# A change to a kernel

A Trainium2 kernel in raw Bass. Each change is traced through the code before it is run; then its result is given, and at the end why.

## The inputs

From the reference program:

~~~python
kernel_name = 'mk_flamingo_gated_d1_seqx_r8_84c938'
~~~

The reference program's inputs, by name, type and shape:

~~~text
x: float32 [32, 128, 128]
ctx_1024: float32 [32, 128, 128]
g_xattn: float32 [1]
g_ffn: float32 [1]
L0_xattn_W_qkv: float32 [128, 384]
L0_xattn_b_qkv: float32 [384]
L0_xattn_W_out: float32 [128, 128]
L0_xattn_b_out: float32 [128]
L0_ffn_Wg: float32 [128, 8]
L0_ffn_W1: float32 [8, 128, 512]
L0_ffn_b1: float32 [8, 512]
L0_ffn_W2: float32 [8, 512, 128]
L0_ffn_b2: float32 [8, 128]
~~~

## The kernel

This version passes the check below. Parts that the changes do not touch are left out, as marked.

~~~python
from contextlib import ExitStack
import concourse.bass as bass
from concourse import mybir
F32 = mybir.dt.float32
BF16 = mybir.dt.bfloat16
U32 = mybir.dt.uint32
ALU = mybir.AluOpType
ACT = mybir.ActivationFunctionType
AX = mybir.AxisListType
P = 128
GB = 4
BODY = 8
EPS = 1e-5
Q_PARTS = (0, 0, 0, 1, 1, 2)
K_PARTS = (0, 1, 2, 0, 1, 0)
REC = 2 * P + 2
def flamingo_kernel(nc, x, ctx_in, g_xattn, g_ffn, w_qkv, b_qkv, w_out, b_out, wg, w1, b1, w2, b2, consts, out):
    B, L, D = x.shape
    E, _, F = w1.shape
    T = B * L
    CAP = -(-T // E)
    HEADS = 16
    HD = D // HEADS
    HV = 32
    SCALE = float(HD) ** -0.5
    NG = B // GB
    GT = GB * L
    SLOTS = len(Q_PARTS)
    KR = SLOTS * HD
    KM = KR + 2
    FC = F // P
    ET = CAP // P
    NONE = 2 * T
    LOOP0, LOOP1 = BODY, B - BODY
    FIRST, LAST = -8, 4 * (NG - 1) + 11
    assert L == P and D == P and CAP == 4 * P and F == 4 * P and E == 8
    with ExitStack() as ctx:
        def sb(name, shape, dt=F32):
            return ctx.enter_context(nc.sbuf_tensor(name, shape, dt))
        def ps(name):
            return ctx.enter_context(nc.psum_tensor(name, [P, 2, 512], F32))
        def sem(name):
            return ctx.enter_context(nc.semaphore(name))
        def sem2(name):
            return [sem(name + "0"), sem(name + "1")]
        rec_dram = nc.dram_tensor("rec_dram", (T, REC), F32).ap()
        S = ps("S")
        TS = ps("TS")
        O = ps("O")
        X = ps("X")
# ... lines 51 to 54 left out
        ident_b = sb("ident_b", [P, P], BF16)
# ... lines 56 to 75 left out
        c_sb = [sb(f"c_sb{i}", [P, GB, D]) for i in range(2)]
        cT = [sb(f"cT{i}", [P, GT]) for i in range(2)]
        xn = sb("xn", [P, GB, D])
        xnT = sb("xnT", [P, GT])
# ... lines 80 to 84 left out
        parts = [[sb(f"parts_{s}{i}", [P, 3, GT], BF16) for i in range(2)] for s in "qk"]
        qp = [sb(f"qp{i}", [P, HEADS, GT], BF16) for i in range(2)]
        kp = [sb(f"kp{i}", [P, HEADS, GT], BF16) for i in range(2)]
        vals = [sb(f"vals{i}", [P, GB, HEADS, HV]) for i in range(2)]
        ones_row = sb("ones_row", [2 * HEADS, GT], BF16)
        oraw = [sb(f"oraw{i}", [P, 4 * L]) for i in range(2)]
        negm = [sb(f"negm{i}", [P, HEADS]) for i in range(2)]
        mpart = [sb(f"mpart{i}", [P, 2, HEADS], BF16) for i in range(2)]
        mrow = [sb(f"mrow{i}", [2 * HEADS, P], BF16) for i in range(2)]
        prob = [sb(f"prob{i}", [P, HEADS * L]) for i in range(2)]
        rl = sb("rl", [P, HEADS])
        on = [sb(f"on{i}", [P, D]) for i in range(2)]
        onT = [sb(f"onT{i}", [P, L]) for i in range(2)]
        st2 = sb("st2", [P, GB, 6])
        mv2 = sb("mv2", [P, GB, 2])
        rs2 = sb("rs2", [P, 4, GB])
        rec = [sb(f"rec{i}", [P, GB, REC]) for i in range(2)]
        xn2T = sb("xn2T", [P, GT])
        lgs = sb("lgs", [P, GB, E])
        lmax = sb("lmax", [P, GB])
# ... lines 105 to 136 left out
        x1_out, sent = sem("x1_out"), sem2("sent")
        p_cT, p_xT, p_q, p_k, p_v = sem("p_cT"), sem("p_xT"), sem("p_q"), sem("p_k"), sem("p_v")
        g_zero = sem("g_zero")
        v_ones, g_vals = sem("v_ones"), sem("g_vals")
        p_back, a_O, s_ones = sem("p_back"), sem("a_O"), sem("s_ones")
        p_S, p_m, p_T, p_O, p_oT, p_at = sem("p_S"), sem("p_m"), sem("p_T"), sem("p_O"), sem("p_oT"), sem("p_at")
        p_nT, p_lg, p_pos = sem("p_nT"), sem("p_lg"), sem("p_pos")
        a_cT, a_xT, a_q, a_k, a_m = sem("a_cT"), sem("a_xT"), sem("a_q"), sem("a_k"), sem("a_m")
        a_exp, a_oT, a_nT, a_lexp = sem("a_exp"), sem("a_oT"), sem("a_nT"), sem("a_lexp")
        v_st1, v_mv1, v_xn, v_v, v_red, v_m1, v_m = (sem("v_st1"), sem("v_mv1"), sem("v_xn"), sem("v_v"), sem("v_red"),
                                                     sem("v_m1"), sem("v_m"))
        v_rl, v_on, v_x1, v_st2, v_mv2, a_xn2 = sem("v_rl"), sem("v_on"), sem("v_x1"), sem("v_st2"), sem("v_mv2"), sem("a_xn2")
        v_lg, v_ldif, v_route, v_mask, v_pos, v_place, v_slot = (sem("v_lg"), sem("v_ldif"), sem("v_route"), sem("v_mask"),
                                                                sem("v_pos"), sem("v_place"), sem("v_slot"))
        g_e1, g_rs1, g_e2, g_rs2, g_xb, g_spl, g_q, g_k = (sem("g_e1"), sem("g_rs1"), sem("g_e2"), sem("g_rs2"), sem("g_xb"),
                                                           sem("g_spl"), sem("g_q"), sem("g_k"))
        g_fence, a_qf, a_kf = sem("g_fence"), sem("a_qf"), sem("a_kf")
# ... lines 154 to 156 left out
        a_eT, a_H, v_H, v_yb, v_gate2, v_tok, v_fin = (sem("a_eT"), sem("a_H"), sem("v_H"), sem("v_yb"), sem("v_gate2"),
                                                       sem("v_tok"), sem("v_fin"))
        x_v = x.rearrange("b p d -> p b d")
        out_v = out.rearrange("b p d -> p b d")
        out_rows = out.rearrange("b p d -> (b p) d")
        ctx_v = ctx_in.rearrange("b p d -> p b d")
        rec_v = rec_dram.rearrange("(e t p) c -> e p t c", t=ET, p=P)
        def per_batch(v, r, per=1):
            return v if r is None else r * (per * BODY) + v
        def per_group(v, r, per=1):
            return v if r is None else r * (per * BODY // GB) + v
        def is_batch(n):
            return 0 <= n < B
        def is_group(g):
            return 0 <= g < NG
        BATCH_TASKS = ("m", "at", "back", "oT")
        def x_tasks(c):
            j, g = c % GB, c // GB
            first = {0: ("v", g), 2: ("cT", g + 2), 3: ("k", g + 2)}.get(j)
            third = {2: ("lg", g - 2), 3: ("pos", g - 2)}.get(j)
            second = {1: ("nT", g - 2), 2: ("xT", g + 2), 3: ("q", g + 2)}.get(j)
            bank0 = [("m", c - 1), ("at", c - 5), second]
            bank1 = [first, ("back", c - 4), third, ("oT", c - 4)]
            ok = lambda t: t is not None and (is_batch(t[1]) if t[0] in BATCH_TASKS else is_group(t[1]))
            return [[t for t in bank0 if ok(t)], [t for t in bank1 if ok(t)]]
        before = {}
        for bank in range(2):
            last = None
            for c in range(FIRST, LAST + 1):
                for t in x_tasks(c)[bank]:
                    before[t] = last
                    last = t
        emptied = {"v": v_v, "cT": a_cT, "k": a_kf, "lg": v_lg, "pos": v_pos, "nT": a_nT, "xT": a_xT, "q": a_qf,
                   "m": a_m, "at": v_x1, "back": v_on, "oT": a_oT}
        def bank_free(eng, name, idx, r):
            t = before[(name, idx)]
            if t is not None:
                step = per_batch if t[0] in BATCH_TASKS else per_group
                eng.wait_ge(emptied[t[0]], step(t[1] + 1, r))
        def run_steps(step_fn, eng):
            for c in range(FIRST, LOOP0):
                step_fn(c, None)
            with eng.Fori(0, (LOOP1 - LOOP0) // BODY) as r:
                for c in range(LOOP0, LOOP0 + BODY):
                    step_fn(c, r)
            for c in range(LOOP1, LAST + 1):
                step_fn(c, None)
        block = ctx.enter_context(nc.Block())
        @block.sync
        def _(sp):
# ... lines 207 to 214 left out
            def moved(view, offset):
                return view if offset is None else bass.AP(view.tensor, offset, view.ap)
            def load_w1(e, at):
                sp.dma_start(w1s[e % 2][:], moved(w1[e % 2], at)).then_inc(w1_in[e % 2], 16)
            def load_w2(e, at):
                sp.dma_start(w2s[e % 2][:], moved(w2[e % 2].rearrange("(f p) n -> p f n", p=P), at)).then_inc(w2_in[e % 2], 16)
            scratch = sp.alloc_register("ready")
            def ready(*values):
                for v in values:
                    if not isinstance(v, int):
                        sp.reg_mov(scratch, v)
            def late_loads():
                sp.dma_start(x_sb[:, GB:2 * GB, :], x_v[:, GB:2 * GB, :]).then_inc(x_in[1], 16)
                sp.dma_start(bv[:], b_qkv[2 * D:3 * D].rearrange("(a n) -> a n", a=1).broadcast_to([P, D])).then_inc(s_late, 16)
                sp.dma_start(bout[:], b_out.rearrange("(a n) -> a n", a=1).broadcast_to([P, D])).then_inc(s_late, 16)
                sp.dma_start(wout[:], w_out).then_inc(s_late, 16)
                sp.dma_start(wg_sb[:], wg).then_inc(s_late, 16)
            def step(c, r):
                j, g = c % GB, c // GB
                loads, stores = j == 0 and is_group(g + 2), j == 0 and is_group(g - 2)
                if j == 0:
                    ready(per_batch(c, r), per_group(g + 1, r), per_batch(GB * (g - 2) + GB, r))
                if is_batch(c - 1):
                    sp.wait_ge(a_m, per_batch(c, r))
                if loads and g + 2 >= 2:
                    sp.wait_ge(p_cT, per_group(g + 1, r))
                if is_batch(c - 1):
                    n, p = c - 1, (c - 1) % 2
                    G = n // GB
                    t0 = (n % GB) * L
                    sp.dma_start(qp[G % 2][KR:KM, :, t0:t0 + L], mrow[p][:]).then_inc(m_in[p], 16)
                if loads:
                    sp.dma_start(c_sb[g % 2][:], ctx_v[:, bass.ds(per_group((g + 2) * GB, r, GB), GB), :]).then_inc(c_in[g % 2], 16)
                if stores:
                    sp.wait_ge(v_x1, per_batch(GB * (g - 2) + GB, r))
                    sl = bass.ds(per_group((g - 2) * GB, r, GB), GB)
                    sp.dma_start(out_v[:, sl, :], rec[g % 2][:, :, D:2 * D]).then_inc(x1_out, 16)
                if is_group(g + 1) and j in (2, 3):
                    H, p = g + 1, (g + 1) % 2
                    if j == 2:
                        ready(per_batch(4 * (GB * H - 5) + 4, r, 4), per_group(H + 1, r))
                        if H >= 2:
                            sp.wait_ge(p_T, per_batch(4 * (GB * H - 5) + 4, r, 4))
                        sp.wait_ge(g_k, per_group(H + 1, r))
                        sp.wait_ge(a_k, per_group(H + 1, r))
                    pieces = [("k", s) for s in range(SLOTS)] + [("q", s) for s in range(SLOTS)]
                    for side, s in (pieces[:8] if j == 2 else pieces[8:]):
                        if (side, s) == ("q", 0):
                            sp.wait_ge(g_q, per_group(H + 1, r))
                            sp.wait_ge(a_q, per_group(H + 1, r))
                        dst = (kp if side == "k" else qp)[p][s * HD:(s + 1) * HD, :, :]
                        src = parts[side == "k"][p][:, (K_PARTS if side == "k" else Q_PARTS)[s], :]
                        sp.dma_start(dst, src).then_inc((k_in if side == "k" else q_in)[p], 16)
                if c == -8:
                    late_loads()
                if c == 0:
                    sp.dma_start(x_sb[:, 2 * GB:, :], x_v[:, 2 * GB:, :]).then_inc(x_in[2], 16)
                if c == -1:
                    sp.wait_ge(v_ones, 1)
                    for i in range(2):
                        sp.dma_start(kp[i][KR:KM, :, :], ones_row[:]).then_inc(s_ones, 16)
                if c == 2:
                    for e in range(2):
                        load_w1(e, None)
                        load_w2(e, None)
                    sp.dma_start(b1_all[:], b1.rearrange("e (f p) -> p e f", p=P),
                                 allow_slow_non_contiguous=True).then_inc(b12_in, 16)
                    sp.dma_start(b2_all[:], b2.rearrange("(a e) n -> a (e n)", a=1).broadcast_to([P, E * D])).then_inc(b12_in, 16)
            run_steps(step, sp)
            def load_xe(e, at):
                sp.dma_start(xe[e % 2][:], moved(rec_v[e % 2][:, :, 0:D], at)).then_inc(xe_in[e % 2], 16)
            def load_xr(e, at):
                sp.dma_start(xr[e % 2][:], moved(rec_v[e % 2][:, :, D:REC], at)).then_inc(xr_in[e % 2], 16)
            for p in range(2):
                sp.wait_ge(sent[p], 16 + 16 * GB * (NG // 2))
# ... lines 290 to 308 left out
            for p in range(2):
                sp.wait_ge(fin_out[p], 16 * ET * (E // 2))
        @block.tensor
        def _(pe):
            def group_task(name, idx, r):
                bank_free(pe, name, idx, r)
                if name == "cT":
                    pe.wait_ge(c_in[idx % 2], per_group(16 * (idx // 2) + 16, r, 8))
                    if idx == 0:
                        pe.wait_ge(s_cst, 16)
                    for k in range(GB):
                        mm = nc.tensor.transpose(X[:, 1, k * L:(k + 1) * L], c_sb[idx % 2][:, k, :], ident)
                    mm.then_inc(p_cT, 1)
                elif name == "xT":
                    pe.wait_ge(v_xn, per_group(idx + 1, r))
                    for k in range(GB):
                        mm = nc.tensor.transpose(X[:, 0, k * L:(k + 1) * L], xn[:, k, :], ident)
                    mm.then_inc(p_xT, 1)
                elif name == "k":
                    pe.wait_ge(a_cT, per_group(idx + 1, r))
                    if idx == 0:
                        pe.wait_ge(s_vset, 1)
                    nc.tensor.matmul(X[:, 1, :], wk_dh[:], cT[idx % 2][:], start=True, stop=True).then_inc(p_k, 1)
                elif name == "q":
                    pe.wait_ge(a_xT, per_group(idx + 1, r))
                    nc.tensor.matmul(X[:, 0, :], wq_dh[:], xnT[:], start=True, stop=True).then_inc(p_q, 1)
                elif name == "v":
                    for k in range(GB):
                        mm = nc.tensor.matmul(X[:, 1, k * L:(k + 1) * L], cT[idx % 2][:, k * L:(k + 1) * L],
                                              wqkv[:, 2 * D:3 * D], start=True, stop=True)
                    mm.then_inc(p_v, 1)
                elif name == "nT":
                    pe.wait_ge(a_xn2, per_group(idx + 1, r))
                    for k in range(GB):
                        mm = nc.tensor.transpose(X[:, 0, k * L:(k + 1) * L], rec[idx % 2][:, k, 0:D], ident)
                    mm.then_inc(p_nT, 1)
                elif name == "lg":
                    pe.wait_ge(a_nT, per_group(idx + 1, r))
                    for k in range(GB):
                        mm = nc.tensor.matmul(X[:, 1, k * E:(k + 1) * E], xn2T[:, k * L:(k + 1) * L], wg_sb[:],
                                              start=True, stop=True)
                    mm.then_inc(p_lg, 1)
                elif name == "pos":
                    pe.wait_ge(v_mask, per_group(idx + 1, r))
                    for k in range(GB):
                        o = X[:, 1, k * E:(k + 1) * E]
                        nc.tensor.matmul(o, before_b[:], mask[:, k, :], start=True, stop=False)
                        for k2 in range(k):
                            nc.tensor.matmul(o, ones_b[:], mask[:, k2, :], start=False, stop=False)
                        mm = nc.tensor.matmul(o, ones_b[:], seen[:], start=False, stop=True)
                    mm.then_inc(p_pos, 1)
            def scores(n, q, r):
                G, t0 = n // GB, (n % GB) * L
                if q == 0 and n % GB == 0:
                    pe.wait_ge(q_in[G % 2], per_group(96 * (G // 2) + 96, r, 48))
                    pe.wait_ge(k_in[G % 2], per_group(96 * (G // 2) + 96, r, 48))
                if 4 * n + q >= 2:
                    pe.wait_ge(v_red, per_batch(4 * n + q - 1, r, 4))
                for h in range(4 * q, 4 * q + 4):
                    o = (h % 4) * L
                    mm = nc.tensor.matmul(S[:, q % 2, o:o + L], qp[G % 2][0:KR, h, t0:t0 + L],
                                          kp[G % 2][0:KR, h, t0:t0 + L], start=True, stop=True)
                mm.then_inc(p_S, 1)
            def shifted(n, q, r):
                G, t0 = n // GB, (n % GB) * L
                if q == 0:
                    if n == 0:
                        pe.wait_ge(s_ones, 32)
                    pe.wait_ge(m_in[n % 2], per_batch(16 * (n // 2) + 16, r, 8))
                if 4 * n + q >= 2:
                    pe.wait_ge(a_exp, per_batch(4 * n + q - 1, r, 4))
                for h in range(4 * q, 4 * q + 4):
                    o = (h % 4) * L
                    mm = nc.tensor.matmul(TS[:, q % 2, o:o + L], kp[G % 2][0:KM, h, t0:t0 + L],
                                          qp[G % 2][0:KM, h, t0:t0 + L], start=True, stop=True)
                mm.then_inc(p_T, 1)
            def values(n, q, r):
                G, k = n // GB, n % GB
                pe.wait_ge(a_exp, per_batch(4 * n + q + 1, r, 4))
                if q == 0:
                    if k == 0:
                        pe.wait_ge(v_v, per_group(G + 1, r))
                    if n >= 2:
                        pe.wait_ge(a_O, per_batch(n - 1, r))
                for h in range(4 * q, 4 * q + 4):
                    i = h % 4
                    mm = nc.tensor.matmul(O[i * HV:(i + 1) * HV, n % 2, q * L:(q + 1) * L], vals[G % 2][:, k, h, :],
                                          prob[n % 2][:, h * L:(h + 1) * L], start=True, stop=True)
                if q == 3:
                    mm.then_inc(p_O, 1)
            def step(c, r):
                todo = x_tasks(c)
                groups = [t for bank in todo for t in bank if t[0] not in BATCH_TASKS]
                at_q = {0: [t for t in groups if t[0] in ("v", "cT", "k")], 1: [],
                        2: [t for t in groups if t[0] in ("lg", "pos", "nT", "xT", "q")], 3: []}
                for q in range(4):
                    if is_batch(c):
                        scores(c, q, r)
                    if is_batch(c - 2):
                        shifted(c - 2, q, r)
                    if q == 1 and is_batch(c - 1):
                        bank_free(pe, "m", c - 1, r)
                        pe.wait_ge(v_m, per_batch(c, r))
                        nc.tensor.transpose(X[:, 0, 0:P // 2].bitcast(BF16)[0:2 * HEADS, :],
                                            mpart[(c - 1) % 2][:].rearrange("p j h -> p (j h)"), ident_b[:]).then_inc(p_m, 1)
                    for t in at_q[q]:
                        group_task(t[0], t[1], r)
                    if q == 1 and is_batch(c - 5):
                        bank_free(pe, "at", c - 5, r)
                        pe.wait_ge(a_oT, per_batch(c - 4, r))
                        nc.tensor.matmul(X[:, 0, 0:D], onT[(c - 5) % 2][:], wout_g[:], start=True, stop=True).then_inc(p_at, 1)
                    if q == 1 and is_batch(c - 4):
                        bank_free(pe, "back", c - 4, r)
                        pe.wait_ge(a_O, per_batch(c - 3, r))
                        for i in range(4):
                            mm = nc.tensor.transpose(X[:, 1, i * L:(i + 1) * L], oraw[c % 2][:, i * L:(i + 1) * L], ident)
                        mm.then_inc(p_back, 1)
                    if q == 3 and is_batch(c - 4):
                        bank_free(pe, "oT", c - 4, r)
                        pe.wait_ge(v_on, per_batch(c - 3, r))
                        nc.tensor.transpose(X[:, 1, 0:L], on[c % 2][:], ident).then_inc(p_oT, 1)
                    if is_batch(c - 3):
                        values(c - 3, q, r)
            run_steps(step, pe)
            def two(v, r, per=1):
                return v if r is None else r * (2 * per) + v
            def turn(e, r):
                pe.wait_ge(xe_in[e % 2], two(16 * (e // 2) + 16, r, 8))
                if e >= 2:
                    pe.wait_ge(a_eT, two(e - 1, r))
                for t in range(ET):
                    mm = nc.tensor.transpose(S[:, e % 2, t * P:(t + 1) * P], xe[e % 2][:, t, 0:D], ident)
                mm.then_inc(p_eT, 1)
            def hidden(e, r):
                pe.wait_ge(a_eT, two(e + 1, r))
                pe.wait_ge(w1_in[e % 2], two(16 * (e // 2) + 16, r, 8))
                for f in range(FC):
                    if e >= 1:
                        pe.wait_ge(a_H if f % 2 == 0 else v_H, two(2 * (e - 1) + f // 2 + 1, r, 2))
                    bank = (TS if f % 2 == 0 else O)[:, f // 2, :]
                    nc.tensor.matmul(bank, w1s[e % 2][:, f * P:(f + 1) * P], xeT[e % 2][:], start=True, stop=True).then_inc(p_H, 1)
            def outputs(e, r):
                pe.wait_ge(a_H, two(2 * e + 2, r, 2))
                pe.wait_ge(v_H, two(2 * e + 2, r, 2))
                pe.wait_ge(w2_in[e % 2], two(16 * (e // 2) + 16, r, 8))
                if e >= 2:
                    pe.wait_ge(v_yb, two(e - 1, r))
                for t in range(ET):
                    for f in range(FC):
                        mm = nc.tensor.matmul(X[:, e % 2, t * P:(t + 1) * P], hid[e % 2][:, f, t * P:(t + 1) * P],
                                              w2s[e % 2][:, f, :], start=(f == 0), stop=(f == FC - 1))
                mm.then_inc(p_Y, 1)
# ... lines 461 to 478 left out
        def _(act):
            def proj(side, H, r):
                act.wait_ge((p_q, p_k)[side], per_group(H + 1, r))
                if H >= 1:
                    act.wait_ge((g_q, g_k)[side], per_group(H, r))
                bias = bq_s[:, 0:1] if side == 0 else bqk[:, 1:2]
                nc.scalar.activation(full[side][:], X[:, side, :], ACT.Identity, bias=bias,
                                     scale=(SCALE, 1.0)[side]).then_inc((a_qf, a_kf)[side], 1)
            def first_part(side, H, r):
                act.wait_ge((a_qf, a_kf)[side], per_group(H + 1, r))
                if H >= 2:
                    act.wait_ge((q_in, k_in)[side][H % 2], per_group(96 * (H // 2), r, 48))
                nc.scalar.activation(parts[side][H % 2][:, 0, :], full[side][:], ACT.Copy).then_inc((a_q, a_k)[side], 1)
            def exps(n, q, r):
                act.wait_ge(p_T, per_batch(4 * n + q + 1, r, 4))
                if n >= 2:
                    if q == 0:
                        act.wait_ge(p_O, per_batch(n - 1, r))
                nc.scalar.activation(prob[n % 2][:, q * 512:(q + 1) * 512], TS[:, q % 2, :], ACT.Exp).then_inc(a_exp, 1)
            def step(c, r):
                j, g = c % GB, c // GB
                if is_batch(c - 4):
                    n = c - 4
                    act.wait_ge(p_O, per_batch(n + 1, r))
                    if n >= 2:
                        act.wait_ge(p_back, per_batch(n - 1, r))
                    nc.scalar.activation(oraw[n % 2][:], O[:, n % 2, :], ACT.Copy).then_inc(a_O, 1)
                if is_batch(c - 2):
                    exps(c - 2, 0, r)
                if j == 1 and is_group(g - 2):
                    G = g - 2
                    act.wait_ge(g_rs2, per_group(G + 1, r))
                    for k in range(GB):
                        ins = nc.scalar.activation(rec[G % 2][:, k, 0:D], rec[G % 2][:, k, D:2 * D], ACT.Identity,
                                                   bias=rs2[:, 3, k:k + 1], scale=rs2[:, 1, k:k + 1])
                    ins.then_inc(a_xn2, 1)
                if j == 2 and is_group(g + 2):
                    H = g + 2
                    act.wait_ge(p_cT, per_group(H + 1, r))
                    if H >= 2:
                        act.wait_ge(p_v, per_group(H - 1, r))
                    nc.scalar.activation(cT[H % 2][:], X[:, 1, :], ACT.Copy).then_inc(a_cT, 1)
                if j == 3 and is_group(g + 2):
                    proj(1, g + 2, r)
                if is_batch(c - 1):
                    n = c - 1
                    act.wait_ge(p_m, per_batch(n + 1, r))
                    if n >= 2:
                        act.wait_ge(m_in[n % 2], per_batch(16 * (n // 2), r, 8))
                    nc.scalar.activation(mrow[n % 2][:], X[:, 0, 0:P // 2].bitcast(BF16)[0:2 * HEADS, :],
                                         ACT.Copy).then_inc(a_m, 1)
                if is_batch(c - 2):
                    exps(c - 2, 1, r)
                if j == 3 and is_group(g + 2):
                    first_part(1, g + 2, r)
                if is_batch(c - 2):
                    exps(c - 2, 2, r)
                if j == 1 and is_group(g - 2):
                    G = g - 2
                    act.wait_ge(p_nT, per_group(G + 1, r))
                    nc.scalar.activation(xn2T[:], X[:, 0, :], ACT.Copy).then_inc(a_nT, 1)
                if j == 2 and is_group(g + 2):
                    H = g + 2
                    act.wait_ge(p_xT, per_group(H + 1, r))
                    if H >= 1:
                        act.wait_ge(p_q, per_group(H, r))
                    nc.scalar.activation(xnT[:], X[:, 0, :], ACT.Copy).then_inc(a_xT, 1)
                if j == 3 and is_group(g + 2):
                    proj(0, g + 2, r)
                if is_batch(c - 2):
                    exps(c - 2, 3, r)
                if j == 3 and is_group(g + 2):
                    first_part(0, g + 2, r)
                if is_batch(c - 4):
                    n = c - 4
                    act.wait_ge(p_oT, per_batch(n + 1, r))
                    if n >= 2:
                        act.wait_ge(p_at, per_batch(n - 1, r))
                    nc.scalar.activation(onT[n % 2][:], X[:, 1, 0:L], ACT.Copy).then_inc(a_oT, 1)
                if j == 2 and is_group(g - 2):
                    G = g - 2
                    act.wait_ge(v_ldif, per_group(G + 1, r))
                    nc.scalar.activation(lexp[:], ldif[:], ACT.Exp).then_inc(a_lexp, 1)
            act.wait_ge(s_bias, 64)
            nc.scalar.activation(tg[:], gains[:], ACT.Tanh).then_inc(s_tanh, 1)
            act.wait_ge(s_vset, 1)
            run_steps(step, act)
            def two(v, r, per=1):
                return v if r is None else r * (2 * per) + v
            def expert(e, r):
                p = e % 2
                act.wait_ge(p_eT, two(e + 1, r))
                if e >= 2:
                    act.wait_ge(p_H, two(4 * (e - 1), r, 4))
                nc.scalar.activation(xeT[p][:], S[:, p, :], ACT.Copy).then_inc(a_eT, 1)
                for f in (0, 2):
                    act.wait_ge(p_H, two(4 * e + f + 1, r, 4))
                    if e >= 2 and f == 0:
                        act.wait_ge(p_Y, two(e - 1, r))
                    nc.scalar.activation(hid[p][:, f, :], TS[:, f // 2, :], ACT.Relu, bias=b1_act[p][:, 0, f:f + 1]).then_inc(a_H, 1)
                if e < E - 1:
                    load_b1(e + 1, r)
            def load_b1(e, r):
                nc.scalar.activation(b1_act[e % 2][:], b1_all[:, bass.ds(two(e, r), 1), :], ACT.Copy)
            act.wait_ge(b12_in, 32)
            load_b1(0, None)
            expert(0, None)
            expert(1, None)
            with act.Fori(0, (E - 4) // 2) as r:
                for e in (2, 3):
                    expert(e, r)
# ... lines 590 to 592 left out
        def _(dve):
            V = nc.vector
            def fence(i):
                return V.tensor_tensor(fence_v[:, i:i + 1], ident[:, 0:1], ident[:, 0:1], ALU.mult)
            def top(n, q, r):
                dve.wait_ge(p_S, per_batch(4 * n + q + 1, r, 4))
                if n >= 2 and q == 0:
                    dve.wait_ge(v_m, per_batch(n - 1, r))
                V.tensor_reduce(negm[n % 2][:, 4 * q:4 * q + 4], S[:, q % 2, :].rearrange("p (h k) -> p h k", h=4),
                                AX.X, ALU.max, negate=True).then_inc(v_red, 1)
            def split_copy(n, r):
                dve.wait_ge(v_red, per_batch(4 * n + 4, r, 4))
                if n >= 2:
                    dve.wait_ge(p_m, per_batch(n - 1, r))
                V.tensor_copy(mpart[n % 2][:, 0, :], negm[n % 2][:]).then_inc(v_m1, 1)
            def split_rest(n, r):
                dve.wait_ge(v_m1, per_batch(n + 1, r))
                V.tensor_tensor(mpart[n % 2][:, 1, :], negm[n % 2][:], mpart[n % 2][:, 0, :], ALU.subtract).then_inc(v_m, 1)
            def normalise(n, r):
                o = X[:, 1, :].rearrange("p (h v) -> p h v", v=HV)
                dve.wait_ge(p_back, per_batch(n + 1, r))
                if n >= 1:
                    dve.wait_ge(v_on, per_batch(n, r))
                V.reciprocal(rl[:], o[:, :, HD]).then_inc(v_rl, 1)
                dve.wait_ge(v_rl, per_batch(n + 1, r))
                if n >= 2:
                    dve.wait_ge(p_oT, per_batch(n - 1, r))
                V.tensor_tensor(on[n % 2][:].rearrange("p (h d) -> p h d", d=HD), o[:, :, 0:HD],
                                rl[:].unsqueeze(2).broadcast_to([P, HEADS, HD]), ALU.mult).then_inc(v_on, 1)
            def residual(n, r):
                dve.wait_ge(p_at, per_batch(n + 1, r))
                dve.wait_ge(g_xb, per_group(n // GB + 1, r))
                G, row1 = n // GB, rec[n // GB % 2][:, n % GB, D:2 * D]
                if n % GB == 0:
                    dve.wait_ge(sent[G % 2], per_group(64 * (G // 2) + 16, r, 32))
                    if G >= 1:
                        dve.wait_ge(x1_out, per_group(16 * G, r, 16))
                row = x_sb[:, bass.ds(per_batch(n, r), 1), :].rearrange("p o d -> p (o d)")
                V.tensor_tensor(row1, X[:, 0, 0:D], row, ALU.add).then_inc(v_x1, 1)
                dve.wait_ge(v_x1, per_batch(n + 1, r))
                V.bn_stats(st2[:, n % GB, :], row1).then_inc(v_st2, 1)
            def moments2(G, r):
                dve.wait_ge(v_st2, per_batch(GB * G + GB, r))
                fence(1)
                for k in range(GB):
                    mm = V.bn_aggr(mv2[:, k, :], st2[:, k, :])
                mm.then_inc(v_mv2, 1)
            def moments1(H, r):
                if H >= 1:
                    dve.wait_ge(v_xn, per_group(H, r))
                else:
                    dve.wait_ge(x_in[0], 16)
                if H in (1, 2):
                    dve.wait_ge(x_in[H], 16)
                fence(2)
                for k in range(GB):
                    row = x_sb[:, bass.ds(per_group(H * GB + k, r, GB), 1), :].rearrange("p o d -> p (o d)")
                    mm = V.bn_stats(st1[:, k, :], row)
                mm.then_inc(v_st1, 1)
            def gathered1(H, r):
                dve.wait_ge(v_st1, per_group(H + 1, r))
                fence(4)
                for k in range(GB):
                    mm = V.bn_aggr(mv1[:, k, :], st1[:, k, :])
                mm.then_inc(v_mv1, 1)
            def normed1(H, r):
                dve.wait_ge(g_rs1, per_group(H + 1, r))
                if H >= 1:
                    dve.wait_ge(p_xT, per_group(H, r))
                for k in range(GB):
                    row = x_sb[:, bass.ds(per_group(H * GB + k, r, GB), 1), :].rearrange("p o d -> p (o d)")
                    mm = V.tensor_scalar(xn[:, k, :], row, rs1[:, 1, k:k + 1], rs1[:, 3, k:k + 1], ALU.mult, ALU.add)
                mm.then_inc(v_xn, 1)
            def value_rows(G, r):
                dve.wait_ge(p_v, per_group(G + 1, r))
                if G == 0:
                    dve.wait_ge(g_vals, 2)
                if G >= 2:
                    dve.wait_ge(p_O, per_batch(GB * (G - 2) + GB, r))
                V.tensor_tensor(vals[G % 2][:, :, :, 0:HD], X[:, 1, :].rearrange("p (k h d) -> p k h d", k=GB, d=HD),
                                bv[:].rearrange("p (h d) -> p h d", d=HD).unsqueeze(1).broadcast_to([P, GB, HEADS, HD]),
                                ALU.add).then_inc(v_v, 1)
            ROUTE = 4
            def route(G, r, n):
                def done(i):
                    dve.wait_ge(v_route, per_group(ROUTE * G + i, r, ROUTE))
                dve.wait_ge(v_lg, per_group(G + 1, r))
                V.tensor_reduce(lmax[:], lgs[:], AX.X, ALU.max).then_inc(v_route, 1)
                V.tensor_reduce(seen_g[:], mask[:].rearrange("p k e -> p e k"), AX.X, ALU.add)
                if is_batch(n):
                    split_copy(n, r)
                done(1)
                V.tensor_tensor(cand[:], lgs[:], lmax[:].unsqueeze(2).broadcast_to([P, GB, E]), ALU.is_lt).then_inc(v_route, 1)
                V.tensor_tensor(ldif[:], lgs[:], lmax[:].unsqueeze(2).broadcast_to([P, GB, E]), ALU.subtract).then_inc(v_ldif, 1)
                if is_batch(n):
                    split_rest(n, r)
                done(2)
# ... lines 690 to 695 left out
            PLACE = 2
            def logits(G, r):
                dve.wait_ge(p_lg, per_group(G + 1, r))
                if G >= 1:
                    dve.wait_ge(v_slot, per_group(G, r))
                V.tensor_copy(lgs[:].rearrange("p k e -> p (k e)"), X[:, 1, 0:GB * E]).then_inc(v_lg, 1)
            def positions(G, r):
                dve.wait_ge(p_pos, per_group(G + 1, r))
                V.tensor_tensor(at_e[:].rearrange("p k e -> p (k e)"), X[:, 1, 0:GB * E],
                                mask[:].rearrange("p k e -> p (k e)"), ALU.mult).then_inc(v_pos, 1)
            def place(G, r):
                def done(i):
                    dve.wait_ge(v_place, per_group(PLACE * G + i, r, PLACE))
                dve.wait_ge(v_pos, per_group(G + 1, r))
                dve.wait_ge(a_lexp, per_group(G + 1, r))
                V.tensor_reduce(loc[:], at_e[:], AX.X, ALU.add)
                V.tensor_reduce(lsum[:], lexp[:], AX.X, ALU.add).then_inc(v_place, 1)
                V.tensor_copy(rec[G % 2][:, :, 2 * D + 1], token_code[:, bass.ds(per_group(G * GB, r, GB), GB)])
                done(1)
                V.tensor_scalar(over[:], loc[:], float(CAP), float(NONE), ALU.is_ge, ALU.mult)
                V.scalar_tensor_tensor(base[:], choice[:], float(CAP), loc[:], ALU.mult, ALU.add).then_inc(v_place, 1)
                V.reciprocal(rec[G % 2][:, :, 2 * D], lsum[:])
                done(2)
                V.tensor_tensor(slot[G % 2][:], base[:], over[:], ALU.add).then_inc(v_slot, 1)
            def step(c, r):
                j, g = c % GB, c // GB
                if is_batch(c):
                    top(c, 0, r)
                if j == 1 and is_group(g + 2):
                    gathered1(g + 2, r)
                if j == 0 and is_group(g):
                    value_rows(g, r)
                if is_batch(c):
                    top(c, 1, r)
                if is_batch(c - 4):
                    normalise(c - 4, r)
                if is_batch(c - 5):
                    residual(c - 5, r)
                if j == 0 and is_group(g - 2):
                    moments2(g - 2, r)
                if is_batch(c):
                    top(c, 2, r)
                if j == 2 and is_group(g - 2):
                    logits(g - 2, r)
                if j == 3 and is_group(g - 2):
                    positions(g - 2, r)
                if is_batch(c):
                    top(c, 3, r)
                if j == 2 and is_group(g - 2):
                    route(g - 2, r, c)
                elif is_batch(c):
                    split_copy(c, r)
                    split_rest(c, r)
                if j == 0 and is_group(g + 2):
                    moments1(g + 2, r)
                if j == 1 and is_group(g + 2):
                    normed1(g + 2, r)
                if j == 3 and is_group(g - 2):
                    place(g - 2, r)
            dve.wait_ge(s_cst, 16)
            V.tensor_copy(ident_b[:], ident)
            V.tensor_copy(before_b[:], cst[:, P:2 * P])
            V.memset(ones_b[:], 1.0)
            V.memset(mask[:], 0.0)
            V.memset(seen[:], 0.0)
            V.memset(ones_row[:], 1.0).then_inc(v_ones, 1)
            dve.wait_ge(s_wqkv, 16)
            dve.wait_ge(s_bias, 64)
            V.tensor_scalar(bq_s[:], bqk[:, 0:1], SCALE, None, ALU.mult)
            V.tensor_copy(wq_dh[:].rearrange("p (d h) -> p d h", h=HEADS), wqkv[:, 0:D].rearrange("p (h d) -> p d h", d=HD))
            V.tensor_copy(wk_dh[:].rearrange("p (d h) -> p d h", h=HEADS),
                          wqkv[:, D:2 * D].rearrange("p (h d) -> p d h", d=HD)).then_inc(s_vset, 1)
            for c in range(FIRST, LOOP0):
                if c == -4:
                    dve.wait_ge(s_late, 64)
# ... lines 771 to 779 left out
            def two(v, r, per=1):
                return v if r is None else r * (2 * per) + v
            def relus(e, r):
                p = e % 2
                for f in (1, 3):
                    dve.wait_ge(p_H, two(4 * e + f + 1, r, 4))
                    if e >= 2 and f == 1:
                        dve.wait_ge(p_Y, two(e - 1, r))
                    if f == 1 and e < E - 1:
                        if e >= 1:
                            dve.wait_ge(v_H, two(2 * e, r, 2))
                        load_b1(e + 1, r)
                    V.tensor_scalar(hid[p][:, f, :], O[:, f // 2, :], b1_dve[p][:, 0, f:f + 1], 0.0, ALU.add, ALU.max).then_inc(v_H, 1)
            def load_b1(e, r):
                return V.tensor_copy(b1_dve[e % 2][:], b1_all[:, bass.ds(two(e, r), 1), :])
            def finish(e, r):
                p = e % 2
# ... lines 797 to 827 left out
        def _(pool):
            G_ = nc.gpsimd
            def fence():
                return G_.tensor_tensor(fence_p[:], pool_c[:, 0, 0:1], pool_c[:, 0, 0:1], ALU.add).then_inc(g_fence, 1)
            def root(H, r, mv, rs, ready, e, done, used):
                pool.wait_ge(ready, per_group(H + 1, r))
                if H >= 1:
                    pool.wait_ge(used, per_group(H, r))
                G_.tensor_tensor(rs[:, 0, :], mv[:, :, 1], pool_c[:, 0, :], ALU.add)
                G_.tensor_tensor(rs[:, 2, :], pool_c[:, 2, :], mv[:, :, 0], ALU.subtract).then_inc(e, 1)
                pool.wait_ge(e, per_group(2 * H + 1, r, 2))
                G_.tensor_tensor(rs[:, 1, :], rs[:, 0, :], pool_c[:, 1, :], ALU.pow).then_inc(e, 1)
                pool.wait_ge(e, per_group(2 * H + 2, r, 2))
                G_.tensor_tensor(rs[:, 3, :], rs[:, 2, :], rs[:, 1, :], ALU.mult).then_inc(done, 1)
            def split(side, H, r):
                p, turn = H % 2, 2 * H + (0 if side == 1 else 1)
                pool.wait_ge((a_q, a_k)[side], per_group(H + 1, r))
                if H >= 1:
                    pool.wait_ge((g_q, g_k)[side], per_group(H, r))
                first = parts[side][p][:, 0, :]
                G_.tensor_tensor(rest[side][:], full[side][:], first, ALU.subtract)
                G_.tensor_tensor(parts[side][p][:, 1, :], full[side][:], first, ALU.subtract).then_inc(g_spl, 1)
                pool.wait_ge(g_spl, per_group(turn + 1, r, 2))
                G_.tensor_tensor(parts[side][p][:, 2, :], rest[side][:], parts[side][p][:, 1, :],
                                 ALU.subtract).then_inc((g_q, g_k)[side], 1)
            def scatter(G, r):
                p = G % 2
                if G == 0:
                    for q in sent:
                        pool.wait_ge(q, 16)
                pool.wait_ge(v_slot, per_group(G + 1, r))
                if G == NG - 1:
                    pool.wait_ge(g_fence, NG - 1)
                fence()
                for k in range(GB):
                    G_.indirect_dma_start(rec_dram, bass.IndirectOffsetOnAxis(slot[p][:, k:k + 1], 0), rec[p][:, k, :], None,
                                          bounds_check=T - 1, oob_is_err=False).then_inc(sent[p], 16)
            def step(c, r):
                j, g = c % GB, c // GB
                if j == 0 and is_group(g - 2):
                    root(g - 2, r, mv2, rs2, v_mv2, g_e2, g_rs2, a_xn2)
                if j == 0 and g - 3 == NG - 2:
                    scatter(NG - 2, None)
                if c == 0:
                    pool.wait_ge(s_zero, 1)
                    for i in range(2):
                        pool.dma_start(rec_dram[i * (T // 2):(i + 1) * (T // 2), :].rearrange("(p a) c -> p a c", p=P),
                                       zeros[:].unsqueeze(1).broadcast_to([P, T // P // 2, REC])).then_inc(sent[i], 16)
                if j == 0 and is_group(g + 1):
                    split(1, g + 1, r)
                if j == 1 and is_group(g + 2):
                    root(g + 2, r, mv1, rs1, v_mv1, g_e1, g_rs1, v_xn)
                if j == 1 and is_group(g + 1):
                    split(0, g + 1, r)
                if j == 2 and is_group(g + 1):
                    H = g + 1
                    pool.wait_ge(v_xn, per_group(H + 1, r))
                    if H <= 0:
                        pool.wait_ge(s_vset, 2)
                    rows = x_sb[:, bass.ds(per_group(H * GB, r, GB), GB), :]
                    G_.tensor_tensor(rows, rows, bout_g[:].unsqueeze(1).broadcast_to([P, GB, D]), ALU.add).then_inc(g_xb, 1)
                if j == 3 and is_group(g - 2) and g - 2 != NG - 2:
                    scatter(g - 2, r)
# ... lines 891 to 901 left out
            def rows_out(e, r):
                p = e % 2
                pool.wait_ge(v_fin, e + 1 if r is None else r * 2 + (e + 1))
                pool.wait_ge(v_tok, e + 1 if r is None else r * 2 + (e + 1))
                pool.wait_ge(g_fence, r * 2 + (NG + e))
                fence()
                for t in range(ET):
                    G_.indirect_dma_start(out_rows, bass.IndirectOffsetOnAxis(tok[p][:, t:t + 1], 0), fin[p][:, t, :], None,
                                          bounds_check=T - 1, oob_is_err=False).then_inc(fin_out[p], 16)
# ... lines 911 to 914 left out
_INS = ['x', 'ctx_1024', 'g_xattn', 'g_ffn', 'L0_xattn_W_qkv', 'L0_xattn_b_qkv', 'L0_xattn_W_out', 'L0_xattn_b_out',
        'L0_ffn_Wg', 'L0_ffn_W1', 'L0_ffn_b1', 'L0_ffn_W2', 'L0_ffn_b2']
def kernel(**inputs):
# ... lines 918 to 923 left out
    for name in _INS:
        a = _np.ascontiguousarray(inputs[name])
        arrays[f"in_{name}_dram"] = a
        args.append(nc.dram_tensor(f"in_{name}_dram", a.shape, _mybir.dt.from_np(a.dtype), kind="ExternalInput").ap())
    n_b, n_e, n_k = inputs['x'].shape[0], inputs['L0_ffn_Wg'].shape[1], GB
    tokens = _np.arange(n_b * P, dtype=_np.float32).reshape(n_b, P).T
    consts = _np.concatenate([_np.eye(P), _np.triu(_np.ones((P, P)), 1),
                              _np.tile(_np.arange(n_e), (P, n_k)), 2 * n_b * P - tokens], axis=1).astype(_np.float32)
    arrays["in_consts_dram"] = consts
    args.append(nc.dram_tensor("in_consts_dram", consts.shape, _mybir.dt.float32, kind="ExternalInput").ap())
    shape = tuple(inputs['x'].shape)
    args.append(nc.dram_tensor("out_0_dram", shape, _mybir.dt.float32, kind="ExternalOutput").ap())
# ... lines 936 to 939 left out
~~~

## The check

Each version is built for the chip and then run in the instruction-level simulator with its race detector on. The run must end, and the outputs must be finite and agree with the reference within bounds. A version can fail by a data race, a semaphore race, a deadlock, NaN or inf, wrong values, a read of memory that it has not written, or a refusal by the build. The simulator fills memory that was never written with NaN and refuses most reads of bytes that still belong to an earlier tile.

## Change 1, to the kernel above

~~~diff
--- before.py
+++ after.py
@@ -172,10 +172,10 @@
         BATCH_TASKS = ("m", "at", "back", "oT")
         def x_tasks(c):
             j, g = c % GB, c // GB
-            first = {0: ("v", g), 2: ("cT", g + 2), 3: ("k", g + 2)}.get(j)
+            first = {1: ("v", g), 2: ("cT", g + 2), 3: ("k", g + 2)}.get(j)
             third = {2: ("lg", g - 2), 3: ("pos", g - 2)}.get(j)
             second = {1: ("nT", g - 2), 2: ("xT", g + 2), 3: ("q", g + 2)}.get(j)
-            bank0 = [("m", c - 1), ("at", c - 5), second]
+            bank0 = [("at", c - 5), ("m", c - 1), second]
             bank1 = [first, ("back", c - 4), third, ("oT", c - 4)]
             ok = lambda t: t is not None and (is_batch(t[1]) if t[0] in BATCH_TASKS else is_group(t[1]))
             return [[t for t in bank0 if ok(t)], [t for t in bank1 if ok(t)]]
@@ -400,23 +400,24 @@
                 todo = x_tasks(c)
                 groups = [t for bank in todo for t in bank if t[0] not in BATCH_TASKS]
                 at_q = {0: [t for t in groups if t[0] in ("v", "cT", "k")], 1: [],
-                        2: [t for t in groups if t[0] in ("lg", "pos", "nT", "xT", "q")], 3: []}
+                        2: [t for t in groups if t[0] in ("lg", "pos", "xT", "q")],
+                        3: [t for t in groups if t[0] == "nT"]}
                 for q in range(4):
                     if is_batch(c):
                         scores(c, q, r)
                     if is_batch(c - 2):
                         shifted(c - 2, q, r)
-                    if q == 1 and is_batch(c - 1):
-                        bank_free(pe, "m", c - 1, r)
-                        pe.wait_ge(v_m, per_batch(c, r))
-                        nc.tensor.transpose(X[:, 0, 0:P // 2].bitcast(BF16)[0:2 * HEADS, :],
-                                            mpart[(c - 1) % 2][:].rearrange("p j h -> p (j h)"), ident_b[:]).then_inc(p_m, 1)
                     for t in at_q[q]:
                         group_task(t[0], t[1], r)
                     if q == 1 and is_batch(c - 5):
                         bank_free(pe, "at", c - 5, r)
                         pe.wait_ge(a_oT, per_batch(c - 4, r))
                         nc.tensor.matmul(X[:, 0, 0:D], onT[(c - 5) % 2][:], wout_g[:], start=True, stop=True).then_inc(p_at, 1)
+                    if q == 1 and is_batch(c - 1):
+                        bank_free(pe, "m", c - 1, r)
+                        pe.wait_ge(v_m, per_batch(c, r))
+                        nc.tensor.transpose(X[:, 0, 0:P // 2].bitcast(BF16)[0:2 * HEADS, :],
+                                            mpart[(c - 1) % 2][:].rearrange("p j h -> p (j h)"), ident_b[:]).then_inc(p_m, 1)
                     if q == 1 and is_batch(c - 4):
                         bank_free(pe, "back", c - 4, r)
                         pe.wait_ge(a_O, per_batch(c - 3, r))
@@ -495,6 +496,13 @@
                     if q == 0:
                         act.wait_ge(p_O, per_batch(n - 1, r))
                 nc.scalar.activation(prob[n % 2][:, q * 512:(q + 1) * 512], TS[:, q % 2, :], ACT.Exp).then_inc(a_exp, 1)
+            def norm2(G, r, ks):
+                if ks[0] == 0:
+                    act.wait_ge(g_rs2, per_group(G + 1, r))
+                for k in ks:
+                    ins = nc.scalar.activation(rec[G % 2][:, k, 0:D], rec[G % 2][:, k, D:2 * D], ACT.Identity,
+                                               bias=rs2[:, 3, k:k + 1], scale=rs2[:, 1, k:k + 1])
+                return ins
             def step(c, r):
                 j, g = c % GB, c // GB
                 if is_batch(c - 4):
@@ -505,13 +513,6 @@
                     nc.scalar.activation(oraw[n % 2][:], O[:, n % 2, :], ACT.Copy).then_inc(a_O, 1)
                 if is_batch(c - 2):
                     exps(c - 2, 0, r)
-                if j == 1 and is_group(g - 2):
-                    G = g - 2
-                    act.wait_ge(g_rs2, per_group(G + 1, r))
-                    for k in range(GB):
-                        ins = nc.scalar.activation(rec[G % 2][:, k, 0:D], rec[G % 2][:, k, D:2 * D], ACT.Identity,
-                                                   bias=rs2[:, 3, k:k + 1], scale=rs2[:, 1, k:k + 1])
-                    ins.then_inc(a_xn2, 1)
                 if j == 2 and is_group(g + 2):
                     H = g + 2
                     act.wait_ge(p_cT, per_group(H + 1, r))
@@ -527,16 +528,16 @@
                         act.wait_ge(m_in[n % 2], per_batch(16 * (n // 2), r, 8))
                     nc.scalar.activation(mrow[n % 2][:], X[:, 0, 0:P // 2].bitcast(BF16)[0:2 * HEADS, :],
                                          ACT.Copy).then_inc(a_m, 1)
+                if j == 1 and is_group(g - 2):
+                    norm2(g - 2, r, (0, 1))
                 if is_batch(c - 2):
                     exps(c - 2, 1, r)
+                if j == 1 and is_group(g - 2):
+                    norm2(g - 2, r, (2, 3)).then_inc(a_xn2, 1)
                 if j == 3 and is_group(g + 2):
                     first_part(1, g + 2, r)
                 if is_batch(c - 2):
                     exps(c - 2, 2, r)
-                if j == 1 and is_group(g - 2):
-                    G = g - 2
-                    act.wait_ge(p_nT, per_group(G + 1, r))
-                    nc.scalar.activation(xn2T[:], X[:, 0, :], ACT.Copy).then_inc(a_nT, 1)
                 if j == 2 and is_group(g + 2):
                     H = g + 2
                     act.wait_ge(p_xT, per_group(H + 1, r))
@@ -547,14 +548,18 @@
                     proj(0, g + 2, r)
                 if is_batch(c - 2):
                     exps(c - 2, 3, r)
-                if j == 3 and is_group(g + 2):
-                    first_part(0, g + 2, r)
+                if j == 1 and is_group(g - 2):
+                    G = g - 2
+                    act.wait_ge(p_nT, per_group(G + 1, r))
+                    nc.scalar.activation(xn2T[:], X[:, 0, :], ACT.Copy).then_inc(a_nT, 1)
                 if is_batch(c - 4):
                     n = c - 4
                     act.wait_ge(p_oT, per_batch(n + 1, r))
                     if n >= 2:
                         act.wait_ge(p_at, per_batch(n - 1, r))
                     nc.scalar.activation(onT[n % 2][:], X[:, 1, 0:L], ACT.Copy).then_inc(a_oT, 1)
+                if j == 3 and is_group(g + 2):
+                    first_part(0, g + 2, r)
                 if j == 2 and is_group(g - 2):
                     G = g - 2
                     act.wait_ge(v_ldif, per_group(G + 1, r))
@@ -655,14 +660,15 @@
                 for k in range(GB):
                     mm = V.bn_aggr(mv1[:, k, :], st1[:, k, :])
                 mm.then_inc(v_mv1, 1)
-            def normed1(H, r):
-                dve.wait_ge(g_rs1, per_group(H + 1, r))
-                if H >= 1:
-                    dve.wait_ge(p_xT, per_group(H, r))
-                for k in range(GB):
+            def normed1(H, r, ks):
+                if ks[0] == 0:
+                    dve.wait_ge(g_rs1, per_group(H + 1, r))
+                    if H >= 1:
+                        dve.wait_ge(p_xT, per_group(H, r))
+                for k in ks:
                     row = x_sb[:, bass.ds(per_group(H * GB + k, r, GB), 1), :].rearrange("p o d -> p (o d)")
                     mm = V.tensor_scalar(xn[:, k, :], row, rs1[:, 1, k:k + 1], rs1[:, 3, k:k + 1], ALU.mult, ALU.add)
-                mm.then_inc(v_xn, 1)
+                return mm
             def value_rows(G, r):
                 dve.wait_ge(p_v, per_group(G + 1, r))
                 if G == 0:
@@ -723,7 +729,9 @@
                     top(c, 0, r)
                 if j == 1 and is_group(g + 2):
                     gathered1(g + 2, r)
-                if j == 0 and is_group(g):
+                if j == 2 and is_group(g + 2):
+                    normed1(g + 2, r, (2, 3)).then_inc(v_xn, 1)
+                if j == 1 and is_group(g):
                     value_rows(g, r)
                 if is_batch(c):
                     top(c, 1, r)
@@ -749,7 +757,7 @@
                 if j == 0 and is_group(g + 2):
                     moments1(g + 2, r)
                 if j == 1 and is_group(g + 2):
-                    normed1(g + 2, r)
+                    normed1(g + 2, r, (0, 1))
                 if j == 3 and is_group(g - 2):
                     place(g - 2, r)
             dve.wait_ge(s_cst, 16)
~~~

### Trace

1. Hunks in order.
- `x_tasks`: "v" moves from j=0 to j=1 in bank 1 of X. Bank 0 becomes `("at", c - 5), ("m", c - 1), second`. `before` and some `bank_free` targets change with it.
- PE `step`: "nT" moves from q=2 to q=3. The "m" transpose moves below "at" and stays above "back". X bank 0, `p_m`, `p_at`.
- ACT: new `norm2` splits the four `rec` activations into (0,1) and (2,3). They move after the `mrow` copy, around `exps(c - 2, 1, r)`; `a_xn2` follows the second half.
- ACT: the `xn2T` copy moves after `exps(c - 2, 3, r)`; `first_part(0, ...)` moves after the `onT` copy.
- DVE: `normed1` takes `ks`, with (0,1) at j=1 and (2,3) at j=2; `v_xn` follows the second. `value_rows` moves from j=0 to j=1.

2. Does v at j=1 keep its data? For g=0 it now runs at c=1. `cT[0]` was written by the cT task at c=-6. The next writer, cT(2) at c=2, has `act.wait_ge(p_v, per_group(H - 1, r))`, which is 1, and v(0) supplies it one step earlier. The first consumer, values(0,0), runs at c=3 and waits `v_v` ≥ 1; `value_rows(0)` runs on DVE at c=1. For g=2, `value_rows(2)` at c=9 waits `p_O` ≥ 4, which is values(3,3) at c=6. The predecessor of v(0) in bank 1 is k(1) at c=-1, emptied by `a_kf` ≥ 2. This closes.

3. Does the split `normed1` publish too early? The increment of `v_xn` sits on the last instruction of (2,3), after (0,1) on the same strict FIFO queue of VectorE. The xT task at j=2, q=2 waits `v_xn` ≥ idx+1, and Pool's `g_xb` add at j=2 waits the same. The (2,3) half skips the waits on `g_rs1` and `p_xT`, but (0,1) made them earlier in the same stream. `rs1` is overwritten only after `pool.wait_ge(used, ...)` with `used` = `v_xn`. First trip: H=0 at c=-7 and c=-6. Nothing is lost.

4. Does the PE order agree with the chain in `before`? Bank 0 on PE: at (q=1), m (q=1), then xT or q (q=2) or nT (q=3). Bank 1: first (q=0), back (q=1), lg or pos (q=2), oT (q=3). Both agree with the lists. The order agrees; whether each emptier can run in time is a separate question.

5. Who empties "at" before "m"? The new chain gives `before[("m", c - 1)] = ("at", c - 5)`, and `emptied` maps "at" to `v_x1`. So `bank_free(pe, "m", c - 1, r)` becomes `wait_ge(v_x1, c - 4)`. The only printed increment of `v_x1` is in `residual`: `V.tensor_tensor(row1, X[:, 0, 0:D], row, ALU.add).then_inc(v_x1, 1)`. Before the change, "m" waited for the previous step's second task, or for the previous step's "at" where there was none, so it never needed the current step's residual.

6. Can residual(c-5) run while PE stands at m(c-1)? The DVE step, untouched there, has `normalise(c - 4, r)` directly before `residual(c - 5, r)`. `normalise` opens with `dve.wait_ge(p_back, per_batch(n + 1, r))`, that is `p_back` ≥ c-3. `p_back` is incremented only by PE's "back" block: `mm.then_inc(p_back, 1)`. In the new PE step that block stands after "m" in the same q=1.

7. By hand, steps c=1 to c=4. c-5 is negative, so "at" is absent and "m" waits for older tasks: at c=4, m(3) follows q(2) from c=3 and waits `a_qf` ≥ 3, which ACT's `proj(0, 2)` gives at c=3. back(0) runs at c=4 and sets `p_back` = 1. `normalise(0)` passes; residual does not exist yet, so `v_x1` = 0.

8. By hand, c=5 (j=1, g=1). PE q=0: scores(5,0), shifted(3,0), v(1), values(2,0). PE q=1: scores(5,1), shifted(3,1), then at(0), which waits for m(3)'s `a_m` ≥ 4 from ACT at c=4 and `a_oT` ≥ 1 from ACT's `onT` copy at c=4. at(0) issues and `p_at` = 1. Then m(4): `bank_free` gives `wait_ge(v_x1, 1)`. PE stops there with `v_x1` = 0.
DVE at c=5: top(5,0), gathered1(3) (its input `v_st1` came from DVE at c=4), value_rows(1) (fed by v(1) in q=0), top(5,1), then normalise(1): `wait_ge(p_back, 2)` with `p_back` = 1. back(1) is behind m(4) on PE. residual(0), which would raise `v_x1` to 1, is behind normalise(1) on DVE.

9. Is there an escape? The Trainium skill states strict FIFO for VectorE, so residual(0) cannot pass normalise(1). For TensorE it states that only LDWEIGHTS is pulled ahead and matmuls keep program order, so back(1)'s transposes cannot pass m(4)'s wait. No other engine increments `v_x1` or `p_back` in the printed code. Part of DVE's driver loop is left out, but the `step` body fixes the order. The cycle is PE m(4) → `v_x1` → DVE residual(0) → after normalise(1) → `p_back` → PE back(1) → after m(4). It needs no particular timing.

10. Was the old order free of this? There m(4) went first, waiting on an older task; at(0) waited only `a_m` and `a_oT`; back(1) then issued with no need of residual(0). DVE could take normalise(1) and residual(0) in order. The swap is what closes the loop.

11. Remaining places, briefly. `norm2` runs from c=9 on; its g_rs2 wait sits in the (0,1) half, and `a_xn2` precedes `exps` 2, so nT at q=3 can be met: shifted(.,3) needs only `exps` 1. The `xn2T` copy after `exps` 3 waits `p_nT`, issued after shifted(.,3), so it fits. `first_part(0)` after the `onT` copy delays `a_q`, which Pool's split at the next group's j=1 needs; no loop appears. All these come at or after steps that either pass or lie beyond c=5.

12. Weighing: no earlier race, bad value or unwritten read was found up to c=4. The stall at c=5 is certain on every schedule, and PE and DVE then wait on each other for ever. The forecast is a deadlock.

Verdict before the run: it deadlocks (chance of passing: 2 in 100).

### Result

The version deadlocked.

~~~text
DeadlockException: Deadlock detected!
simulate(): machine quiescent with 7 timeline(s) still parked — deadlock:
  Core 0: DVE waits for PE, PE waits for DVE.
  The program has branches, so an instruction said to be still to come may never run.
  Core 0: DVE is stuck at I-3935 (EventSemaphore, just before kernel.py:621): p_back (Sem130) is 1 and must be >= 2. PE I-729 (Matmult, kernel.py:425) would add 1, but comes 6 instructions after I-722, where PE is stuck; 22 more instructions would add to it.
  Core 0: PE is stuck at I-722 (EventSemaphore, just before kernel.py:419): v_x1 (Sem160) is 0 and must be >= 1. DVE I-3942 (TensorTensor, kernel.py:636) would add 1, but comes 4 instructions after I-3935, where DVE is stuck; 23 more instructions would add to it.
  Core 0: ACT is stuck at I-3057 (EventSemaphore, just before kernel.py:529): p_m (Sem134) is 4 and must be >= 5. PE I-723 (Matmult, kernel.py:419) would add 1, but comes 1 instruction after I-722, where PE is stuck; 19 more instructions would add to it.
  Core 0: PL is stuck at I-5260 (TensorTensor, kernel.py:844): v_mv2 (Sem162) is 0 and must be >= 1. DVE I-4062 (BNStatsAggregate, kernel.py:643) would add 1, but comes 66 instructions after I-3935, where DVE is stuck; 5 more instructions would add to it.
  Core 0: SP is stuck at I-121 (DMACopy, kernel.py:245): a_m (Sem146) is 4 and must be >= 5. ACT I-3058 (Activation, kernel.py:529) would add 1, but comes 1 instruction after I-3057, where ACT is stuck; 19 more instructions would add to it.
~~~

## Trying a fix

Steps 8 and 9 found this ring: PE stands before m(4) with `v_x1` 0 against 1, and DVE in `normalise(1)` with `p_back` 1 against 2. The stops of ACT, Pool and SP follow. Issuing "back" above "m" cuts the ring and keeps "at" before "m".

~~~diff
--- before.py
+++ after.py
@@ -414,9 +414,4 @@
                         pe.wait_ge(a_oT, per_batch(c - 4, r))
                         nc.tensor.matmul(X[:, 0, 0:D], onT[(c - 5) % 2][:], wout_g[:], start=True, stop=True).then_inc(p_at, 1)
-                    if q == 1 and is_batch(c - 1):
-                        bank_free(pe, "m", c - 1, r)
-                        pe.wait_ge(v_m, per_batch(c, r))
-                        nc.tensor.transpose(X[:, 0, 0:P // 2].bitcast(BF16)[0:2 * HEADS, :],
-                                            mpart[(c - 1) % 2][:].rearrange("p j h -> p (j h)"), ident_b[:]).then_inc(p_m, 1)
                     if q == 1 and is_batch(c - 4):
                         bank_free(pe, "back", c - 4, r)
@@ -425,4 +420,9 @@
                             mm = nc.tensor.transpose(X[:, 1, i * L:(i + 1) * L], oraw[c % 2][:, i * L:(i + 1) * L], ident)
                         mm.then_inc(p_back, 1)
+                    if q == 1 and is_batch(c - 1):
+                        bank_free(pe, "m", c - 1, r)
+                        pe.wait_ge(v_m, per_batch(c, r))
+                        nc.tensor.transpose(X[:, 0, 0:P // 2].bitcast(BF16)[0:2 * HEADS, :],
+                                            mpart[(c - 1) % 2][:].rearrange("p j h -> p (j h)"), ident_b[:]).then_inc(p_m, 1)
                     if q == 3 and is_batch(c - 4):
                         bank_free(pe, "oT", c - 4, r)
~~~

With at, back, m on PE, `normalise(c - 4)` and `residual(c - 5)` can both run before m needs `v_x1`. Back waits only for `a_O` and the emptier of v, cT, k or an older oT, all ahead of the `mrow` copy on ACT. Each bank keeps its listed order and all counts stay. The main risk is a fault after c=5, in the moved nT, norm2 or value_rows, that the stall hid; none was found by hand. Chance of passing: 90 in 100.

The patched version passed the check.

The run confirms that the ring is gone and that nothing hidden behind it fails the check; the patched version was not run on a chip. The patch cures the fault and keeps the change. "m" now issues behind the four transposes of "back". The forecast's "all ahead of the `mrow` copy on ACT" is false for "v": `value_rows` on DVE increments `v_v`.

## Why change 1 failed

The rule that decides is program order per engine: an increment that stands behind a wait on its own engine cannot serve a wait whose passing must come first. The printed code shows the ring. The Trainium skill's hang page lists an unsatisfiable set of semaphore waits as a hang cause, so a chip would hang too (not run there).

The kernel before the change also had "back" after "m" and `normalise` before `residual`. There "m" came before "at" in `bank0`, so it waited for an older task.

The trace in hindsight. Steps 5 to 9 decided it.

Step 5 is false in `or for the previous step's "at" where there was none`: at c=2 and c=5 the step before has neither a second task nor an "at", so the old m(1) and m(4) followed m(0) and m(3) and waited `a_m` ≥ 1 and ≥ 4. Its conclusion, no need of the current residual, stands.

Step 9 noted that part of the DVE driver is left out, but `step` is printed. The patched version keeps the moved "v", "nT", `norm2` and `normed1` pieces, so the closures in steps 2, 3 and 11 agree with its pass in the simulator.

To carry over. When a change reorders tasks that share a PSUM bank, look up which engine's semaphore now frees the bank for each task, and check that this increment does not sit, in its engine's program order, behind a wait that needs, directly or through other engines, something the waiting engine issues later.
